# A change to a kernel

A Trainium2 kernel in raw Bass. Each change is traced through the code before it is run; then its result is given, and at the end why.

## The kernel

This version passes the check below.

~~~python
from contextlib import ExitStack
import numpy as np
import concourse.bass as bass
from concourse import mybir
BATCH, FEATS, DIM = 2048, 26, 128
HID1, HID2 = 512, 256
ONEHOT = [4, 6, 7, 9, 10, 15, 17, 19, 22, 0]
VECS = FEATS + 1
PAIRS = VECS * (VECS - 1) // 2
KT = 3
KP = PAIRS // KT
TILES = 16
P = 128
def build(nc, dense_t, ids, ids_t, tables, weights, y):
    fp32, fp32r, fp16, i32 = (mybir.dt.float32, mybir.dt.float32r, mybir.dt.float16, mybir.dt.int32)
    ALU, ACT = mybir.AluOpType, mybir.ActivationFunctionType
    TD = 2
    DUOS = TILES // TD
    DS = TD * P
    RP = 125
    GATHERED = [f for f in reversed(range(FEATS)) if f not in ONEHOT]
    NH, NG = len(ONEHOT), len(GATHERED)
    CH = [tables[f].shape[0] // RP for f in ONEHOT]
    CH_AT = [sum(CH[:n]) for n in range(NH)]
    CH_MAX = max(CH)
    assert all(tables[f].shape[0] == RP * c for f, c in zip(ONEHOT, CH)) and NG % 2 == 0
    PACKS = 2 * NH
    PW = CH_MAX // 2
    RING = 6
    RAWS, HIGHS = 3, 2
    PARTS = 2
    FG = 2
    GROUPS = NG // FG
    ROWS_RING = 6
    M1, M2 = HID1 // P, HID2 // P
    GC = VECS - 1
    HALF = 16
    BL = 32
    PAD = BL - GC
    HALVES = 2 * TD
    VEC_USES = GROUPS + HALVES
    W1 = TD
    W2 = W1 + M1
    W3 = W2 + M2
    NW = W3 + 1
    ROWS_AFTER = {}
    for j in range(GROUPS):
        ROWS_AFTER.setdefault((2 * j + 1) * (PACKS - 1) // (2 * GROUPS), []).append(j)
    TURN_AFTER = {RING - 1: 0, RING + 3: 1}
    PAIRS_AFTER = {6: 0, 11: 1}
    LAYER1_AFTER = {13: 0, 14: 1, 15: 2, 16: 3}
    LAYER2_AFTER = {18: 0, 19: 1}
    def place(v):
        return VECS - 1 - v
    def pairs_of(c, n):
        end = PAD + PAIRS - c * (c + 1) // 2
        return slice(end - 1, end - 1 - n if end > n else None, -1)
    ids_v = ids.rearrange("(p t) f -> p t f", t=TILES)
    ctx = ExitStack()
    with ctx:
        def sb(name, shape, dt=fp32):
            return ctx.enter_context(nc.sbuf_tensor(name, shape, dt))
        def bank(name):
            return ctx.enter_context(nc.psum_tensor(name, [P, 512], fp32))
        def sem(name):
            return ctx.enter_context(nc.semaphore(name))
        ids_all = sb("ids_all", [P, TILES, FEATS], i32)
        rows = sb("rows", [P, ROWS_RING, FG, TD, DIM])
        xT = sb("xT", [P, 2, DS])
        vecT = sb("vecT", [P, DS, VECS])
        parts = sb("parts", [RP, PARTS, sum(CH), DIM], fp32r)
        onehot = sb("onehot", [RP, RING, PW, DS], fp32r)
        lines = sb("lines", [33, BATCH])
        ids_i = lines[0:NH, 0:BATCH // 2].bitcast(i32)
        idsT = lines[0:NH, BATCH // 2:BATCH].bitcast(fp16)
        y_row = lines[32:33, :]
        pick = sb("pick", [NH, NH, P], fp16)
        row_f = sb("row_f", [RP, CH_MAX])
        row_8 = sb("row_8", [RP, CH_MAX])
        row_i = sb("row_i", [RP, 2 * CH_MAX], i32)
        ident = sb("ident", [P, P])
        late_len = max(2 * (PAD + PAIRS) + KT * DS + 3 * BL * GC + (M1 + M2) * DS, (RAWS + HIGHS) * CH_MAX * DIM)
        late = sb("late", [P, late_len])
        tables_at = [late[0:RP, n * CH_MAX * DIM:(n + 1) * CH_MAX * DIM] for n in range(RAWS + HIGHS)]
        raw, high = tables_at[:RAWS], tables_at[RAWS:]
        at = 0
        def late_view(n):
            nonlocal at
            at += n
            return late[:, at - n:at]
        pairs = late_view(2 * (PAD + PAIRS)).rearrange("p (t m) -> p t m", t=2)
        pairsT = late_view(KT * DS).rearrange("p (k s) -> p k s", k=KT)
        dots = late_view(2 * BL * GC).rearrange("p (t i c) -> p t i c", t=2, c=GC)
        turned = late_view(GC * BL).rearrange("p (c i) -> p c i", c=GC)
        h1 = late_view(M1 * DS).rearrange("p (m s) -> p m s", m=M1)
        h2 = late_view(M2 * DS).rearrange("p (m s) -> p m s", m=M2)
        w_all = sb("w_all", [P, weights.shape[1]])
        w1x = w_all[:, 0:HID1]
        w1x2 = w_all[:, HID1:2 * HID1]
        w1p = w_all[0:KP, 2 * HID1:(2 + KT) * HID1].rearrange("p (k n) -> p k n", k=KT)
        w2_at = (2 + KT) * HID1
        w2_sb = w_all[:, w2_at:w2_at + M1 * HID2].rearrange("p (k n) -> p k n", k=M1)
        small = w2_at + M1 * HID2
        w3_sb = w_all[:, small:small + M2]
        b1_sb = w_all[:, small + M2:small + M2 + M1]
        b2_sb = w_all[:, small + M2 + M1:small + 2 * M2 + M1]
        vec_bank = [bank(f"vec_bank{n}") for n in range(2)]
        work_bank = [bank(f"work_bank{n}") for n in range(2)]
        sum_bank = [bank(f"sum_bank{n}") for n in range(2)]
        id_bank = [bank(f"id_bank{n}") for n in range(2)]
        ids_loaded = sem("ids_loaded")
        ids_t_loaded = sem("ids_t_loaded")
        raw_loaded = [sem(f"raw_loaded{n}") for n in range(RAWS)]
        x_loaded = [sem(f"x_loaded{n}") for n in range(2)]
        weights_loaded = sem("weights_loaded")
        gathered = [sem(f"gathered{n}") for n in range(ROWS_RING)]
        ones_set, ident_set, pick_set = sem("ones_set"), sem("ident_set"), sem("pick_set")
        rows_numbered, row_f_set = sem("rows_numbered"), sem("row_f_set")
        ids_cast = sem("ids_cast")
        masked, high_set, low_set = sem("masked"), sem("high_set"), sem("low_set")
        w1x_summed = sem("w1x_summed")
        tr_filled, tr_drained = sem("tr_filled"), sem("tr_drained")
        gram_filled, gram_drained = sem("gram_filled"), sem("gram_drained")
        work_filled, work_drained = sem("work_filled"), sem("work_drained")
        sum_drained = sem("sum_drained")
        id_filled = sem("id_filled")
        x_copied = sem("x_copied")
        tile_turned, pairs_set = sem("tile_turned"), sem("pairs_set")
        pack_set, pack_done = sem("pack_set"), sem("pack_done")
        y_stored = sem("y_stored")
        block = ctx.enter_context(nc.Block())
        @block.sync
        def _(sp):
            sp.dma_start(ids_all[:], ids_v).then_inc(ids_loaded, 16)
            def load_ids_t(half):
                if half:
                    sp.wait_ge(ids_cast, half)
                cols = slice(half * BATCH // 2, (half + 1) * BATCH // 2)
                sp.dma_start(ids_i, ids_t[:, cols]).then_inc(ids_t_loaded, 16)
            def load_raw(n):
                if n >= RAWS:
                    sp.wait_ge(low_set, n - RAWS + 1)
                src = tables[ONEHOT[n]].rearrange("(p c) d -> p (c d)", c=CH[n])
                dst = raw[n % RAWS][:, 0:CH[n] * DIM]
                sp.dma_start(dst[0:120, :], src[0:120, :]).then_inc(raw_loaded[n % RAWS], 16)
                sp.dma_start(dst[120:RP, :], src[120:RP, :]).then_inc(raw_loaded[n % RAWS], 16)
            def load_x(d):
                if d >= 2:
                    sp.wait_ge(work_filled, NW * (d - 2) + W2)
                sp.dma_start(xT[:, d % 2, :], dense_t[:, d * DS:(d + 1) * DS]).then_inc(x_loaded[d % 2], 16)
            load_ids_t(0)
            for n in range(RAWS):
                load_raw(n)
            load_x(0)
            load_ids_t(1)
            for n in range(RAWS, NH):
                load_raw(n)
            sp.dma_start(w_all[:], weights).then_inc(weights_loaded, 16)
            for d in range(1, DUOS):
                load_x(d)
            sp.wait_ge(work_drained, NW * DUOS)
            sp.dma_start(y.rearrange("b o -> o b"), y_row).then_inc(y_stored, 16)
            sp.wait_ge(y_stored, 16)
        @block.gpsimd
        def _(pool):
            nc.gpsimd.memset(ident[:], 0.0).then_inc(ones_set, 1)
            nc.gpsimd.memset(pick[:], 0.0).then_inc(ones_set, 1)
            nc.gpsimd.iota(row_i[:, 0:CH_MAX], pattern=[[1, CH_MAX]], base=0, channel_multiplier=CH_MAX)
            nc.gpsimd.iota(row_i[:, CH_MAX:2 * CH_MAX], pattern=[[1, CH_MAX]], base=0, channel_multiplier=8
                           ).then_inc(rows_numbered, 1)
            pool.wait_ge(ones_set, 2)
            nc.gpsimd.affine_select(out=ident[:], in_=ident[:], compare_op=ALU.not_equal, fill=1.0, base=0,
                                    pattern=[[-1, P]], channel_multiplier=1).then_inc(ident_set, 1)
            nc.gpsimd.affine_select(out=pick[:], in_=pick[:], compare_op=ALU.not_equal, fill=1.0, base=0,
                                    pattern=[[-1, NH], [0, P]], channel_multiplier=1).then_inc(pick_set, 1)
            pool.wait_ge(ids_loaded, 16)
            for g in range(DUOS * GROUPS):
                d, j = g // GROUPS, g % GROUPS
                if g >= ROWS_RING:
                    pool.wait_ge(tr_filled, g - ROWS_RING + 1)
                for n in range(FG):
                    f = GATHERED[FG * j + n]
                    for t in range(TD):
                        nc.gpsimd.indirect_dma_start(
                            rows[:, g % ROWS_RING, n, t, :], None, tables[f],
                            bass.IndirectOffsetOnAxis(ids_all[:, TD * d + t, f:f + 1], 0)
                        ).then_inc(gathered[g % ROWS_RING], 16)
        @block.vector
        def _(dve):
            dve.wait_ge(rows_numbered, 1)
            nc.vector.tensor_copy(row_f[:], row_i[:, 0:CH_MAX]).then_inc(row_f_set, 1)
            nc.vector.tensor_copy(row_8[:], row_i[:, CH_MAX:2 * CH_MAX]).then_inc(row_f_set, 1)
            def cast_ids(half):
                dve.wait_ge(ids_t_loaded, 16 * (half + 1))
                nc.vector.tensor_copy(idsT[:, half * BATCH // 2:(half + 1) * BATCH // 2], ids_i).then_inc(ids_cast, 1)
            def split_table(n):
                size = CH[n] * DIM
                whole, top = raw[n % RAWS][:, 0:size], high[n % HIGHS][:, 0:size]
                dve.wait_ge(raw_loaded[n % RAWS], 32 * (n // RAWS + 1))
                if n >= HIGHS:
                    dve.wait_ge(high_set, n - HIGHS + 1)
                    dve.wait_ge(low_set, n - HIGHS + 1)
                nc.vector.tensor_scalar(top.bitcast(i32), whole.bitcast(i32), -4096, None, ALU.bitwise_and
                                        ).then_inc(masked, 1)
                dve.wait_ge(masked, n + 1)
                low = parts[:, 1, CH_AT[n]:CH_AT[n] + CH[n], :].rearrange("p c d -> p (c d)")
                nc.vector.tensor_tensor(low, whole, top, ALU.subtract).then_inc(low_set, 1)
            def set_pack(d, p):
                n, c0, w = p // 2, (p % 2) * (CH[p // 2] // 2), CH[p // 2] // 2
                use = PACKS * d + p
                if p % 2 == 0:
                    dve.wait_ge(id_filled, NH * d + n + 1)
                if use >= RING:
                    dve.wait_ge(pack_done, use - RING + 1)
                numbers = (row_8 if CH[n] == 8 else row_f)[:, c0:c0 + w]
                got = id_bank[(NH * d + n) % 2][0:RP, 0:DS]
                nc.vector.tensor_tensor(
                    onehot[:, use % RING, 0:w, :],
                    bass.AP(got.tensor, got.offset, [got.ap[0], [0, w], [1, DS]]),
                    bass.AP(numbers.tensor, numbers.offset, [numbers.ap[0], [1, w], [0, DS]]),
                    ALU.is_equal).then_inc(pack_set, 1)
            def turn(tile):
                dve.wait_ge(gram_drained, 2 * tile + 2)
                if tile:
                    dve.wait_ge(pairs_set, tile)
                nc.vector.transpose(turned.rearrange("p c i -> p (c i)"),
                                    dots[:, tile % 2, :, :].rearrange("p i c -> p c i")).then_inc(tile_turned, 1)
                if tile >= 2:
                    dve.wait_ge(work_filled, NW * ((tile - 2) // TD) + (tile - 2) % TD + 1)
                dve.wait_ge(tile_turned, tile + 1)
                for c in range(GC):
                    last = nc.vector.tensor_copy(pairs[:, tile % 2, pairs_of(c, c + 1)], turned[:, c, 0:c + 1])
                last.then_inc(pairs_set, 1)
            cast_ids(0)
            dve.wait_ge(row_f_set, 2)
            for n in range(NH):
                split_table(n)
                for p in range(2 * n, 2 * n + 2):
                    set_pack(0, p)
                if n == 0:
                    cast_ids(1)
            dve.wait_ge(weights_loaded, 16)
            nc.vector.tensor_tensor(w1x, w1x, w1x2, ALU.add).then_inc(w1x_summed, 1)
            for d in range(1, DUOS):
                for p in range(PACKS):
                    set_pack(d, p)
                    if p in TURN_AFTER:
                        turn(TD * (d - 1) + TURN_AFTER[p])
            for t in range(TD):
                turn(TD * (DUOS - 1) + t)
        @block.scalar
        def _(act):
            def set_high(n):
                act.wait_ge(masked, n + 1)
                nc.scalar.copy(parts[:, 0, CH_AT[n]:CH_AT[n] + CH[n], :].rearrange("p c d -> p (c d)"),
                               high[n % HIGHS][:, 0:CH[n] * DIM]).then_inc(high_set, 1)
            def copy_x(d):
                act.wait_ge(x_loaded[d % 2], 16 * (d // 2 + 1))
                if d:
                    act.wait_ge(gram_filled, 2 * TD * d)
                nc.scalar.copy(vecT[:, :, place(0)], xT[:, d % 2, :]).then_inc(x_copied, 1)
            def drain_sum(d, n):
                use = NH * d + n
                act.wait_ge(pack_done, 2 * use + 2)
                nc.scalar.copy(vecT[:, :, place(ONEHOT[n] + 1)], sum_bank[use % 2][:, 0:DS]).then_inc(sum_drained, 1)
            def drain_rows(d, j):
                use = GROUPS * d + j
                low, high_place = (place(GATHERED[FG * j + n] + 1) for n in range(FG))
                act.wait_ge(tr_filled, use + 1)
                nc.scalar.copy(vecT[:, :, low:high_place + 1:high_place - low].rearrange("d s v -> d v s"),
                               vec_bank[(VEC_USES * d + j) % 2][:].rearrange("d (v s) -> d v s", v=FG)
                               ).then_inc(tr_drained, 1)
            def drain_gram(d, t, h):
                tile, use = TD * d + t, VEC_USES * d + GROUPS + 2 * t + h
                if h == 0 and tile >= 2:
                    act.wait_ge(tile_turned, tile - 1)
                act.wait_ge(gram_filled, 2 * tile + h + 1)
                nc.scalar.copy(dots[:, tile % 2, h * HALF:(h + 1) * HALF, :],
                               vec_bank[use % 2][:, 0:HALF * GC].rearrange("p (i f) -> p i f", f=GC)
                               ).then_inc(gram_drained, 1)
            def drain_pairs(d, t):
                use = NW * d + t
                act.wait_ge(work_filled, use + 1)
                nc.scalar.copy(pairsT[0:KP, :, t * P:(t + 1) * P],
                               work_bank[use % 2][0:KP, 0:KT * P].rearrange("m (b s) -> m b s", b=KT)
                               ).then_inc(work_drained, 1)
            def drain_unit(d, at, m, h, b):
                if d == 0 and at == W1 and m == 0:
                    act.wait_ge(weights_loaded, 16)
                use = NW * d + at + m
                act.wait_ge(work_filled, use + 1)
                nc.scalar.activation(h[:, m, :], work_bank[use % 2][:, 0:DS], ACT.Relu,
                                     bias=b[:, m:m + 1]).then_inc(work_drained, 1)
            def drain_y(d):
                use = NW * d + W3
                act.wait_ge(work_filled, use + 1)
                nc.scalar.copy(y_row.rearrange("o (p t) -> o t p", t=TILES)[:, TD * d:TD * (d + 1), :],
                               work_bank[use % 2][0:1, 0:DS].rearrange("o (t p) -> o t p", t=TD)
                               ).then_inc(work_drained, 1)
            def drain_mlp(d, p):
                if p in PAIRS_AFTER:
                    drain_pairs(d, PAIRS_AFTER[p])
                if p in LAYER1_AFTER:
                    drain_unit(d, W1, LAYER1_AFTER[p], h1, b1_sb)
                if p in LAYER2_AFTER:
                    drain_unit(d, W2, LAYER2_AFTER[p], h2, b2_sb)
            for n in range(HIGHS):
                set_high(n)
            for d in range(DUOS):
                if d:
                    copy_x(d)
                for p in range(PACKS):
                    if d == 0 and p % 2 == 0 and p // 2 + HIGHS < NH:
                        set_high(p // 2 + HIGHS)
                    if p % 2:
                        drain_sum(d, p // 2)
                    for j in ROWS_AFTER.get(p, []):
                        drain_rows(d, j)
                    if d:
                        drain_mlp(d - 1, p)
                    elif p == 1:
                        copy_x(0)
                for t in range(TD):
                    for h in range(2):
                        drain_gram(d, t, h)
                    if d and t == 0:
                        drain_y(d - 1)
            for p in range(PACKS):
                drain_mlp(DUOS - 1, p)
            drain_y(DUOS - 1)
        @block.tensor
        def _(pe):
            def spread_ids(use):
                d, n = use // NH, use % NH
                if d >= DUOS:
                    return
                if use >= 2:
                    pe.wait_ge(pack_set, 2 * (use - 1))
                nc.tensor.matmul(id_bank[use % 2][:, 0:DS], pick[:, n, :],
                                 idsT[:, d * DS:(d + 1) * DS], start=True, stop=True).then_inc(id_filled, 1)
            def lookup(d, p):
                n, c0, w = p // 2, (p % 2) * (CH[p // 2] // 2), CH[p // 2] // 2
                use, into = PACKS * d + p, NH * d + n
                if d == 0 and p % 2 == 0:
                    pe.wait_ge(high_set, n + 1)
                    pe.wait_ge(low_set, n + 1)
                if p % 2 == 0 and into >= 2:
                    pe.wait_ge(sum_drained, into - 1)
                pe.wait_ge(pack_set, use + 1)
                for c in range(w):
                    for part in range(PARTS):
                        last = nc.tensor.matmul(sum_bank[into % 2][:, 0:DS],
                                                parts[:, part, CH_AT[n] + c0 + c, :], onehot[:, use % RING, c, :],
                                                start=(p % 2 == 0 and c == 0 and part == 0),
                                                stop=(p % 2 == 1 and c == w - 1 and part == PARTS - 1))
                last.then_inc(pack_done, 1)
            def free_vec(use):
                d, j = (use - 2) // VEC_USES, (use - 2) % VEC_USES
                if use >= 2 and j < GROUPS:
                    pe.wait_ge(tr_drained, GROUPS * d + j + 1)
                elif use >= 2:
                    pe.wait_ge(gram_drained, HALVES * d + j - GROUPS + 1)
            def transpose_rows(d, j):
                use, into = GROUPS * d + j, VEC_USES * d + j
                pe.wait_ge(gathered[use % ROWS_RING], 16 * FG * TD * (use // ROWS_RING + 1))
                free_vec(into)
                for n in range(FG):
                    for t in range(TD):
                        last = nc.tensor.transpose(vec_bank[into % 2][:, (n * TD + t) * P:(n * TD + t + 1) * P],
                                                   rows[:, use % ROWS_RING, n, t, :], ident[:])
                last.then_inc(tr_filled, 1)
            def gram(d, t, h):
                into = VEC_USES * d + GROUPS + 2 * t + h
                free_vec(into)
                for i in range(HALF):
                    for j in range(4):
                        s = t * P + BL * j + h * HALF + i
                        last = nc.tensor.matmul(vec_bank[into % 2][BL * j:BL * j + GC, i * GC:(i + 1) * GC],
                                                vecT[:, s, 0:GC], vecT[:, s, 1:VECS], start=True, stop=True)
                last.then_inc(gram_filled, 1)
            def free_work(use):
                if use >= 2:
                    pe.wait_ge(work_drained, use - 1)
            def transpose_pairs(d, t):
                use = NW * d + t
                pe.wait_ge(pairs_set, TD * d + t + 1)
                free_work(use)
                for b in range(KT):
                    last = nc.tensor.transpose(work_bank[use % 2][0:KP, b * P:(b + 1) * P],
                                               pairs[:, t, PAD + b * KP:PAD + (b + 1) * KP], ident[:])
                last.then_inc(work_filled, 1)
            def layer1(d, m):
                use = NW * d + W1 + m
                free_work(use)
                cols, out = slice(m * P, (m + 1) * P), work_bank[use % 2][:, 0:DS]
                nc.tensor.matmul(out, w1x[:, cols], xT[:, d % 2, :], start=True, stop=False)
                if m == 0:
                    pe.wait_ge(work_drained, NW * d + W1)
                for b in range(KT):
                    last = nc.tensor.matmul(out, w1p[:, b, cols], pairsT[0:KP, b, :],
                                            start=False, stop=(b == KT - 1))
                last.then_inc(work_filled, 1)
            def layer2(d, m):
                use = NW * d + W2 + m
                free_work(use)
                if m == 0:
                    pe.wait_ge(work_drained, NW * d + W2)
                for b in range(M1):
                    last = nc.tensor.matmul(work_bank[use % 2][:, 0:DS], w2_sb[:, b, m * P:(m + 1) * P],
                                            h1[:, b, :], start=(b == 0), stop=(b == M1 - 1))
                last.then_inc(work_filled, 1)
            def layer3(d):
                use = NW * d + W3
                pe.wait_ge(work_drained, use)
                for b in range(M2):
                    last = nc.tensor.matmul(work_bank[use % 2][0:1, 0:DS], w3_sb[:, b:b + 1], h2[:, b, :],
                                            start=(b == 0), stop=(b == M2 - 1))
                last.then_inc(work_filled, 1)
            def mlp(d, p):
                if p in PAIRS_AFTER:
                    transpose_pairs(d, PAIRS_AFTER[p])
                if p in LAYER1_AFTER:
                    layer1(d, LAYER1_AFTER[p])
                if p in LAYER2_AFTER:
                    layer2(d, LAYER2_AFTER[p])
            pe.wait_ge(pick_set, 1)
            pe.wait_ge(ids_cast, 1)
            spread_ids(0)
            spread_ids(1)
            pe.wait_ge(ident_set, 1)
            for d in range(DUOS):
                if d == 1:
                    pe.wait_ge(w1x_summed, 1)
                for p in range(PACKS):
                    if p % 2:
                        if NH * d + p // 2 + 2 == 4 * NH:
                            pe.wait_ge(ids_cast, 2)
                        spread_ids(NH * d + p // 2 + 2)
                    lookup(d, p)
                    for j in ROWS_AFTER.get(p, []):
                        transpose_rows(d, j)
                    if d:
                        mlp(d - 1, p)
                pe.wait_ge(sum_drained, NH * (d + 1))
                pe.wait_ge(tr_drained, GROUPS * (d + 1))
                pe.wait_ge(x_copied, d + 1)
                for t in range(TD):
                    for h in range(2):
                        gram(d, t, h)
                    if d and t == 0:
                        layer3(d - 1)
            for p in range(PACKS):
                mlp(DUOS - 1, p)
            layer3(DUOS - 1)
def kernel(**inputs):
    import concourse.bacc as bacc
    from concourse.bass_utils import run_bass_kernel_spmd
    nc = bacc.Bacc("TRN2", target_bir_lowering=False, num_devices=1)
    arrays, aps = {}, {}
    def add(name, a):
        a = np.ascontiguousarray(a)
        arrays[f"in_{name}"] = a
        aps[name] = nc.dram_tensor(f"in_{name}", a.shape, mybir.dt.from_np(a.dtype), kind="ExternalInput").ap()
    dense, ids = np.asarray(inputs["r_dense_features"]), np.asarray(inputs["ids"])
    add("dense_t", dense.reshape(P, TILES, DIM).transpose(2, 1, 0).reshape(DIM, BATCH))
    add("ids", ids)
    add("ids_t", ids.reshape(P, TILES, FEATS)[:, :, ONEHOT].transpose(2, 1, 0).reshape(len(ONEHOT), BATCH))
    for f in range(FEATS):
        add(f"tbl_{f}", inputs[f"tbl_{f}"])
    w1, w2, w3 = (np.asarray(inputs[f"W_top{n}"]) for n in (1, 2, 3))
    w1p = np.zeros((P, KT, HID1), w1.dtype)
    w1p[:KP] = w1[P:P + PAIRS].reshape(KT, KP, HID1).transpose(1, 0, 2)
    add("weights", np.concatenate([
        w1[0:P], w1[P + PAIRS:P + PAIRS + P], w1p.reshape(P, KT * HID1),
        w2.reshape(HID1 // P, P, HID2).transpose(1, 0, 2).reshape(P, HID1 // P * HID2),
        w3.reshape(HID2 // P, P).T, np.asarray(inputs["b_top1"]).reshape(HID1 // P, P).T,
        np.asarray(inputs["b_top2"]).reshape(HID2 // P, P).T], axis=1))
    y = nc.dram_tensor("out_y", (BATCH, 1), mybir.dt.float32, kind="ExternalOutput").ap()
    build(nc, aps["dense_t"], aps["ids"], aps["ids_t"], [aps[f"tbl_{f}"] for f in range(FEATS)], aps["weights"], y)
    return run_bass_kernel_spmd(nc, [arrays], core_ids=[0]).results[0]["out_y"]
~~~

## The check

Each version is built for the chip and then run in the instruction-level simulator with its race detector on. The run must end, and the outputs must be finite and agree with the reference within bounds. A version can fail by a data race, a semaphore race, a deadlock, NaN or inf, wrong values, a read of memory that it has not written, or a refusal by the build. The simulator fills memory that was never written with NaN and refuses most reads of bytes that still belong to an earlier tile. The race detector takes semaphore waits and drains, with what follows from them, as order. Queue order serves between TensorE's matmuls and transposes, except in the row-tile case below; on another engine it does not order a compute instruction's write after an earlier compute instruction's read, whatever the distance. It also counts as data races, when nothing orders them, two engines on one PSUM bank and 32-partition quadrant, reads included; two matmuls from different row tiles of one tiling mode into one bank and quadrant; and two Pool instructions in which different Q7 cores both read or both write the same 16 partitions, the cores being counted from each operand's start partition. A wait on an engine's compute instruction covers its earlier compute instructions. Most reads of SBUF or PSUM bytes last written under another tensor's name are refused, padding included.

## Change 1, to the kernel above

~~~diff
--- before.py
+++ after.py
@@ -4,7 +4,7 @@
 from concourse import mybir
 BATCH, FEATS, DIM = 2048, 26, 128
 HID1, HID2 = 512, 256
-ONEHOT = [4, 6, 7, 9, 10, 15, 17, 19, 22, 0]
+ONEHOT = [4, 6, 7, 9, 10, 15, 17, 19]
 VECS = FEATS + 1
 PAIRS = VECS * (VECS - 1) // 2
 KT = 3
@@ -38,18 +38,25 @@
     BL = 32
     PAD = BL - GC
     HALVES = 2 * TD
-    VEC_USES = GROUPS + HALVES
-    W1 = TD
-    W2 = W1 + M1
-    W3 = W2 + M2
-    NW = W3 + 1
+    XS = 4
     ROWS_AFTER = {}
     for j in range(GROUPS):
         ROWS_AFTER.setdefault((2 * j + 1) * (PACKS - 1) // (2 * GROUPS), []).append(j)
-    TURN_AFTER = {RING - 1: 0, RING + 3: 1}
-    PAIRS_AFTER = {6: 0, 11: 1}
-    LAYER1_AFTER = {13: 0, 14: 1, 15: 2, 16: 3}
-    LAYER2_AFTER = {18: 0, 19: 1}
+    TURN_AFTER = {RING - 1: (2, 1), RING + 7: (1, 0)}
+    PAIRS_AFTER = {3: (2, 1), 13: (1, 0)}
+    LAYER1_AFTER = {4: [(0, 0), (0, 1), (0, 2)], 5: [(0, 3), (1, 0), (1, 1)], 6: [(1, 2), (1, 3), (2, 0)],
+                    7: [(2, 1), (2, 2), (2, 3)], 8: [(3, 0), (3, 1)], 9: [(3, 2), (3, 3)]}
+    LAYER2_AFTER = {10: [(0, 0), (0, 1), (0, 2)], 11: [(0, 3), (1, 0), (1, 1)], 12: [(1, 2), (1, 3)]}
+    LAYER3_AFTER = 15
+    NW = TD + M1 + M2 + 1
+    def pairs_at(d, t):
+        return NW * d + 1 if t else max(NW * d - 1, 0)
+    def layer1_at(d, m):
+        return NW * d + 2 + m
+    def layer2_at(d, m):
+        return NW * d + 2 + M1 + m
+    def layer3_at(d):
+        return NW * (d + 1) - (d == DUOS - 1)
     def place(v):
         return VECS - 1 - v
     def pairs_of(c, n):
@@ -66,14 +73,13 @@
             return ctx.enter_context(nc.semaphore(name))
         ids_all = sb("ids_all", [P, TILES, FEATS], i32)
         rows = sb("rows", [P, ROWS_RING, FG, TD, DIM])
-        xT = sb("xT", [P, 2, DS])
-        vecT = sb("vecT", [P, DS, VECS])
+        xT = sb("xT", [P, XS, DS])
+        vecT = sb("vecT", [P, 2, DS, VECS])
         parts = sb("parts", [RP, PARTS, sum(CH), DIM], fp32r)
         onehot = sb("onehot", [RP, RING, PW, DS], fp32r)
-        lines = sb("lines", [33, BATCH])
-        ids_i = lines[0:NH, 0:BATCH // 2].bitcast(i32)
-        idsT = lines[0:NH, BATCH // 2:BATCH].bitcast(fp16)
-        y_row = lines[32:33, :]
+        lines = sb("lines", [65, BATCH], fp16)
+        idsT = lines[0:NH, :]
+        y_half = [lines[32 * (h + 1):32 * (h + 1) + 1, :].bitcast(fp32) for h in range(2)]
         pick = sb("pick", [NH, NH, P], fp16)
         row_f = sb("row_f", [RP, CH_MAX])
         row_8 = sb("row_8", [RP, CH_MAX])
@@ -95,6 +101,7 @@
         h1 = late_view(M1 * DS).rearrange("p (m s) -> p m s", m=M1)
         h2 = late_view(M2 * DS).rearrange("p (m s) -> p m s", m=M2)
         w_all = sb("w_all", [P, weights.shape[1]])
+        ids_i = w_all[0:NH, 0:BATCH].bitcast(i32)
         w1x = w_all[:, 0:HID1]
         w1x2 = w_all[:, HID1:2 * HID1]
         w1p = w_all[0:KP, 2 * HID1:(2 + KT) * HID1].rearrange("p (k n) -> p k n", k=KT)
@@ -104,14 +111,14 @@
         w3_sb = w_all[:, small:small + M2]
         b1_sb = w_all[:, small + M2:small + M2 + M1]
         b2_sb = w_all[:, small + M2 + M1:small + 2 * M2 + M1]
-        vec_bank = [bank(f"vec_bank{n}") for n in range(2)]
+        vec_bank, gram_bank = bank("vec_bank"), bank("gram_bank")
         work_bank = [bank(f"work_bank{n}") for n in range(2)]
         sum_bank = [bank(f"sum_bank{n}") for n in range(2)]
         id_bank = [bank(f"id_bank{n}") for n in range(2)]
         ids_loaded = sem("ids_loaded")
         ids_t_loaded = sem("ids_t_loaded")
         raw_loaded = [sem(f"raw_loaded{n}") for n in range(RAWS)]
-        x_loaded = [sem(f"x_loaded{n}") for n in range(2)]
+        x_loaded = [sem(f"x_loaded{n}") for n in range(XS)]
         weights_loaded = sem("weights_loaded")
         gathered = [sem(f"gathered{n}") for n in range(ROWS_RING)]
         ones_set, ident_set, pick_set = sem("ones_set"), sem("ident_set"), sem("pick_set")
@@ -132,11 +139,7 @@
         @block.sync
         def _(sp):
             sp.dma_start(ids_all[:], ids_v).then_inc(ids_loaded, 16)
-            def load_ids_t(half):
-                if half:
-                    sp.wait_ge(ids_cast, half)
-                cols = slice(half * BATCH // 2, (half + 1) * BATCH // 2)
-                sp.dma_start(ids_i, ids_t[:, cols]).then_inc(ids_t_loaded, 16)
+            sp.dma_start(ids_i, ids_t).then_inc(ids_t_loaded, 16)
             def load_raw(n):
                 if n >= RAWS:
                     sp.wait_ge(low_set, n - RAWS + 1)
@@ -145,22 +148,23 @@
                 sp.dma_start(dst[0:120, :], src[0:120, :]).then_inc(raw_loaded[n % RAWS], 16)
                 sp.dma_start(dst[120:RP, :], src[120:RP, :]).then_inc(raw_loaded[n % RAWS], 16)
             def load_x(d):
-                if d >= 2:
-                    sp.wait_ge(work_filled, NW * (d - 2) + W2)
-                sp.dma_start(xT[:, d % 2, :], dense_t[:, d * DS:(d + 1) * DS]).then_inc(x_loaded[d % 2], 16)
-            load_ids_t(0)
+                if d >= XS:
+                    sp.wait_ge(work_filled, layer1_at(d - XS, M1 - 1) + 1)
+                sp.dma_start(xT[:, d % XS, :], dense_t[:, d * DS:(d + 1) * DS]).then_inc(x_loaded[d % XS], 16)
             for n in range(RAWS):
                 load_raw(n)
             load_x(0)
-            load_ids_t(1)
             for n in range(RAWS, NH):
                 load_raw(n)
+            sp.wait_ge(ids_cast, 1)
             sp.dma_start(w_all[:], weights).then_inc(weights_loaded, 16)
             for d in range(1, DUOS):
                 load_x(d)
             sp.wait_ge(work_drained, NW * DUOS)
-            sp.dma_start(y.rearrange("b o -> o b"), y_row).then_inc(y_stored, 16)
-            sp.wait_ge(y_stored, 16)
+            for h in range(2):
+                sp.dma_start(y.rearrange("(p h t) o -> h p (t o)", p=P, h=2)[h:h + 1],
+                             y_half[h].rearrange("o (p t) -> o p t", p=P)).then_inc(y_stored, 16)
+            sp.wait_ge(y_stored, 32)
         @block.gpsimd
         def _(pool):
             nc.gpsimd.memset(ident[:], 0.0).then_inc(ones_set, 1)
@@ -190,9 +194,6 @@
             dve.wait_ge(rows_numbered, 1)
             nc.vector.tensor_copy(row_f[:], row_i[:, 0:CH_MAX]).then_inc(row_f_set, 1)
             nc.vector.tensor_copy(row_8[:], row_i[:, CH_MAX:2 * CH_MAX]).then_inc(row_f_set, 1)
-            def cast_ids(half):
-                dve.wait_ge(ids_t_loaded, 16 * (half + 1))
-                nc.vector.tensor_copy(idsT[:, half * BATCH // 2:(half + 1) * BATCH // 2], ids_i).then_inc(ids_cast, 1)
             def split_table(n):
                 size = CH[n] * DIM
                 whole, top = raw[n % RAWS][:, 0:size], high[n % HIGHS][:, 0:size]
@@ -220,34 +221,34 @@
                     bass.AP(numbers.tensor, numbers.offset, [numbers.ap[0], [1, w], [0, DS]]),
                     ALU.is_equal).then_inc(pack_set, 1)
             def turn(tile):
-                dve.wait_ge(gram_drained, 2 * tile + 2)
+                dve.wait_ge(gram_drained, 2 * (tile + 1))
                 if tile:
                     dve.wait_ge(pairs_set, tile)
                 nc.vector.transpose(turned.rearrange("p c i -> p (c i)"),
                                     dots[:, tile % 2, :, :].rearrange("p i c -> p c i")).then_inc(tile_turned, 1)
                 if tile >= 2:
-                    dve.wait_ge(work_filled, NW * ((tile - 2) // TD) + (tile - 2) % TD + 1)
+                    dve.wait_ge(work_filled, pairs_at(tile // TD - 1, tile % TD) + 1)
                 dve.wait_ge(tile_turned, tile + 1)
                 for c in range(GC):
                     last = nc.vector.tensor_copy(pairs[:, tile % 2, pairs_of(c, c + 1)], turned[:, c, 0:c + 1])
                 last.then_inc(pairs_set, 1)
-            cast_ids(0)
+            dve.wait_ge(ids_t_loaded, 16)
+            nc.vector.tensor_copy(idsT, ids_i).then_inc(ids_cast, 1)
             dve.wait_ge(row_f_set, 2)
             for n in range(NH):
                 split_table(n)
                 for p in range(2 * n, 2 * n + 2):
                     set_pack(0, p)
-                if n == 0:
-                    cast_ids(1)
             dve.wait_ge(weights_loaded, 16)
             nc.vector.tensor_tensor(w1x, w1x, w1x2, ALU.add).then_inc(w1x_summed, 1)
-            for d in range(1, DUOS):
+            for d in range(1, DUOS + 2):
                 for p in range(PACKS):
-                    set_pack(d, p)
+                    if d < DUOS:
+                        set_pack(d, p)
                     if p in TURN_AFTER:
-                        turn(TD * (d - 1) + TURN_AFTER[p])
-            for t in range(TD):
-                turn(TD * (DUOS - 1) + t)
+                        lag, t = TURN_AFTER[p]
+                        if 0 <= d - lag < DUOS:
+                            turn(TD * (d - lag) + t)
         @block.scalar
         def _(act):
             def set_high(n):
@@ -255,79 +256,80 @@
                 nc.scalar.copy(parts[:, 0, CH_AT[n]:CH_AT[n] + CH[n], :].rearrange("p c d -> p (c d)"),
                                high[n % HIGHS][:, 0:CH[n] * DIM]).then_inc(high_set, 1)
             def copy_x(d):
-                act.wait_ge(x_loaded[d % 2], 16 * (d // 2 + 1))
-                if d:
-                    act.wait_ge(gram_filled, 2 * TD * d)
-                nc.scalar.copy(vecT[:, :, place(0)], xT[:, d % 2, :]).then_inc(x_copied, 1)
+                act.wait_ge(x_loaded[d % XS], 16 * (d // XS + 1))
+                if d >= 2:
+                    act.wait_ge(gram_filled, HALVES * (d - 1))
+                nc.scalar.copy(vecT[:, d % 2, :, place(0)], xT[:, d % XS, :]).then_inc(x_copied, 1)
             def drain_sum(d, n):
                 use = NH * d + n
                 act.wait_ge(pack_done, 2 * use + 2)
-                nc.scalar.copy(vecT[:, :, place(ONEHOT[n] + 1)], sum_bank[use % 2][:, 0:DS]).then_inc(sum_drained, 1)
+                nc.scalar.copy(vecT[:, d % 2, :, place(ONEHOT[n] + 1)], sum_bank[use % 2][:, 0:DS]).then_inc(sum_drained, 1)
             def drain_rows(d, j):
                 use = GROUPS * d + j
                 low, high_place = (place(GATHERED[FG * j + n] + 1) for n in range(FG))
                 act.wait_ge(tr_filled, use + 1)
-                nc.scalar.copy(vecT[:, :, low:high_place + 1:high_place - low].rearrange("d s v -> d v s"),
-                               vec_bank[(VEC_USES * d + j) % 2][:].rearrange("d (v s) -> d v s", v=FG)
+                nc.scalar.copy(vecT[:, d % 2, :, low:high_place + 1:high_place - low].rearrange("d s v -> d v s"),
+                               vec_bank[:].rearrange("d (v s) -> d v s", v=FG)
                                ).then_inc(tr_drained, 1)
             def drain_gram(d, t, h):
-                tile, use = TD * d + t, VEC_USES * d + GROUPS + 2 * t + h
+                tile = TD * d + t
                 if h == 0 and tile >= 2:
                     act.wait_ge(tile_turned, tile - 1)
                 act.wait_ge(gram_filled, 2 * tile + h + 1)
                 nc.scalar.copy(dots[:, tile % 2, h * HALF:(h + 1) * HALF, :],
-                               vec_bank[use % 2][:, 0:HALF * GC].rearrange("p (i f) -> p i f", f=GC)
+                               gram_bank[:, 0:HALF * GC].rearrange("p (i f) -> p i f", f=GC)
                                ).then_inc(gram_drained, 1)
             def drain_pairs(d, t):
-                use = NW * d + t
+                use = pairs_at(d, t)
                 act.wait_ge(work_filled, use + 1)
                 nc.scalar.copy(pairsT[0:KP, :, t * P:(t + 1) * P],
                                work_bank[use % 2][0:KP, 0:KT * P].rearrange("m (b s) -> m b s", b=KT)
                                ).then_inc(work_drained, 1)
-            def drain_unit(d, at, m, h, b):
-                if d == 0 and at == W1 and m == 0:
+            def drain_unit(d, use, m, h, b):
+                if use == layer1_at(0, 0):
                     act.wait_ge(weights_loaded, 16)
-                use = NW * d + at + m
                 act.wait_ge(work_filled, use + 1)
                 nc.scalar.activation(h[:, m, :], work_bank[use % 2][:, 0:DS], ACT.Relu,
                                      bias=b[:, m:m + 1]).then_inc(work_drained, 1)
             def drain_y(d):
-                use = NW * d + W3
+                use = layer3_at(d)
                 act.wait_ge(work_filled, use + 1)
-                nc.scalar.copy(y_row.rearrange("o (p t) -> o t p", t=TILES)[:, TD * d:TD * (d + 1), :],
+                t0 = TD * d % (TILES // 2)
+                nc.scalar.copy(y_half[2 * d // DUOS].rearrange("o (p t) -> o t p", p=P)[:, t0:t0 + TD, :],
                                work_bank[use % 2][0:1, 0:DS].rearrange("o (t p) -> o t p", t=TD)
                                ).then_inc(work_drained, 1)
-            def drain_mlp(d, p):
-                if p in PAIRS_AFTER:
-                    drain_pairs(d, PAIRS_AFTER[p])
-                if p in LAYER1_AFTER:
-                    drain_unit(d, W1, LAYER1_AFTER[p], h1, b1_sb)
-                if p in LAYER2_AFTER:
-                    drain_unit(d, W2, LAYER2_AFTER[p], h2, b2_sb)
+            def drain_layers(d, p):
+                for m, b in LAYER1_AFTER.get(p, []):
+                    if b == KT:
+                        drain_unit(d, layer1_at(d, m), m, h1, b1_sb)
+                for m, b in LAYER2_AFTER.get(p, []):
+                    if b == M1 - 1:
+                        drain_unit(d, layer2_at(d, m), m, h2, b2_sb)
+                if p == LAYER3_AFTER:
+                    drain_y(d)
             for n in range(HIGHS):
                 set_high(n)
-            for d in range(DUOS):
-                if d:
+            for d in range(DUOS + 2):
+                if 0 < d < DUOS:
                     copy_x(d)
                 for p in range(PACKS):
                     if d == 0 and p % 2 == 0 and p // 2 + HIGHS < NH:
                         set_high(p // 2 + HIGHS)
-                    if p % 2:
-                        drain_sum(d, p // 2)
-                    for j in ROWS_AFTER.get(p, []):
-                        drain_rows(d, j)
-                    if d:
-                        drain_mlp(d - 1, p)
-                    elif p == 1:
+                    if d < DUOS:
+                        if p % 2:
+                            drain_sum(d, p // 2)
+                        for j in ROWS_AFTER.get(p, []):
+                            drain_rows(d, j)
+                    if d == 0 and p == 1:
                         copy_x(0)
-                for t in range(TD):
-                    for h in range(2):
-                        drain_gram(d, t, h)
-                    if d and t == 0:
-                        drain_y(d - 1)
-            for p in range(PACKS):
-                drain_mlp(DUOS - 1, p)
-            drain_y(DUOS - 1)
+                    if 1 <= d <= DUOS and p % 4 == 3:
+                        drain_gram(d - 1, p // 8, p // 4 % 2)
+                    if p in PAIRS_AFTER:
+                        lag, t = PAIRS_AFTER[p]
+                        if 0 <= d - lag < DUOS:
+                            drain_pairs(d - lag, t)
+                    if d >= 2:
+                        drain_layers(d - 2, p)
         @block.tensor
         def _(pe):
             def spread_ids(use):
@@ -354,104 +356,102 @@
                                                 start=(p % 2 == 0 and c == 0 and part == 0),
                                                 stop=(p % 2 == 1 and c == w - 1 and part == PARTS - 1))
                 last.then_inc(pack_done, 1)
-            def free_vec(use):
-                d, j = (use - 2) // VEC_USES, (use - 2) % VEC_USES
-                if use >= 2 and j < GROUPS:
-                    pe.wait_ge(tr_drained, GROUPS * d + j + 1)
-                elif use >= 2:
-                    pe.wait_ge(gram_drained, HALVES * d + j - GROUPS + 1)
             def transpose_rows(d, j):
-                use, into = GROUPS * d + j, VEC_USES * d + j
+                use = GROUPS * d + j
                 pe.wait_ge(gathered[use % ROWS_RING], 16 * FG * TD * (use // ROWS_RING + 1))
-                free_vec(into)
+                if use:
+                    pe.wait_ge(tr_drained, use)
                 for n in range(FG):
                     for t in range(TD):
-                        last = nc.tensor.transpose(vec_bank[into % 2][:, (n * TD + t) * P:(n * TD + t + 1) * P],
+                        last = nc.tensor.transpose(vec_bank[:, (n * TD + t) * P:(n * TD + t + 1) * P],
                                                    rows[:, use % ROWS_RING, n, t, :], ident[:])
                 last.then_inc(tr_filled, 1)
-            def gram(d, t, h):
-                into = VEC_USES * d + GROUPS + 2 * t + h
-                free_vec(into)
-                for i in range(HALF):
+            def gram(d, p):
+                t, h, part = p // 8, p // 4 % 2, p % 4
+                if p == 0:
+                    pe.wait_ge(sum_drained, NH * (d + 1))
+                    pe.wait_ge(tr_drained, GROUPS * (d + 1))
+                    pe.wait_ge(x_copied, d + 1)
+                if part == 0 and (d or p):
+                    pe.wait_ge(gram_drained, HALVES * d + p // 4)
+                for i in range(part * HALF // 4, (part + 1) * HALF // 4):
                     for j in range(4):
-                        s = t * P + BL * j + h * HALF + i
-                        last = nc.tensor.matmul(vec_bank[into % 2][BL * j:BL * j + GC, i * GC:(i + 1) * GC],
-                                                vecT[:, s, 0:GC], vecT[:, s, 1:VECS], start=True, stop=True)
-                last.then_inc(gram_filled, 1)
+                        last = nc.tensor.matmul(gram_bank[BL * j:BL * j + GC, i * GC:(i + 1) * GC],
+                                                vecT[:, d % 2, t * P + BL * j + h * HALF + i, 0:GC],
+                                                vecT[:, d % 2, t * P + BL * j + h * HALF + i, 1:VECS],
+                                                start=True, stop=True)
+                if part == 3:
+                    last.then_inc(gram_filled, 1)
             def free_work(use):
                 if use >= 2:
                     pe.wait_ge(work_drained, use - 1)
             def transpose_pairs(d, t):
-                use = NW * d + t
+                use = pairs_at(d, t)
                 pe.wait_ge(pairs_set, TD * d + t + 1)
                 free_work(use)
                 for b in range(KT):
                     last = nc.tensor.transpose(work_bank[use % 2][0:KP, b * P:(b + 1) * P],
                                                pairs[:, t, PAD + b * KP:PAD + (b + 1) * KP], ident[:])
                 last.then_inc(work_filled, 1)
-            def layer1(d, m):
-                use = NW * d + W1 + m
-                free_work(use)
+            def layer1(d, m, b):
+                use = layer1_at(d, m)
                 cols, out = slice(m * P, (m + 1) * P), work_bank[use % 2][:, 0:DS]
-                nc.tensor.matmul(out, w1x[:, cols], xT[:, d % 2, :], start=True, stop=False)
-                if m == 0:
-                    pe.wait_ge(work_drained, NW * d + W1)
-                for b in range(KT):
-                    last = nc.tensor.matmul(out, w1p[:, b, cols], pairsT[0:KP, b, :],
-                                            start=False, stop=(b == KT - 1))
-                last.then_inc(work_filled, 1)
-            def layer2(d, m):
-                use = NW * d + W2 + m
-                free_work(use)
-                if m == 0:
-                    pe.wait_ge(work_drained, NW * d + W2)
-                for b in range(M1):
-                    last = nc.tensor.matmul(work_bank[use % 2][:, 0:DS], w2_sb[:, b, m * P:(m + 1) * P],
-                                            h1[:, b, :], start=(b == 0), stop=(b == M1 - 1))
-                last.then_inc(work_filled, 1)
+                if b == 0:
+                    free_work(use)
+                    nc.tensor.matmul(out, w1x[:, cols], xT[:, d % XS, :], start=True, stop=False)
+                    return
+                if m == 0 and b == 1:
+                    pe.wait_ge(work_drained, pairs_at(d, 1) + 1)
+                last = nc.tensor.matmul(out, w1p[:, b - 1, cols], pairsT[0:KP, b - 1, :], start=False, stop=(b == KT))
+                if b == KT:
+                    last.then_inc(work_filled, 1)
+            def layer2(d, m, b):
+                use = layer2_at(d, m)
+                if b == 0:
+                    free_work(use)
+                if m == 0 and b == 0:
+                    pe.wait_ge(work_drained, layer1_at(d, M1 - 1) + 1)
+                last = nc.tensor.matmul(work_bank[use % 2][:, 0:DS], w2_sb[:, b, m * P:(m + 1) * P],
+                                        h1[:, b, :], start=(b == 0), stop=(b == M1 - 1))
+                if b == M1 - 1:
+                    last.then_inc(work_filled, 1)
             def layer3(d):
-                use = NW * d + W3
+                use = layer3_at(d)
                 pe.wait_ge(work_drained, use)
                 for b in range(M2):
                     last = nc.tensor.matmul(work_bank[use % 2][0:1, 0:DS], w3_sb[:, b:b + 1], h2[:, b, :],
                                             start=(b == 0), stop=(b == M2 - 1))
                 last.then_inc(work_filled, 1)
-            def mlp(d, p):
-                if p in PAIRS_AFTER:
-                    transpose_pairs(d, PAIRS_AFTER[p])
-                if p in LAYER1_AFTER:
-                    layer1(d, LAYER1_AFTER[p])
-                if p in LAYER2_AFTER:
-                    layer2(d, LAYER2_AFTER[p])
+            def layers(d, p):
+                for m, b in LAYER1_AFTER.get(p, []):
+                    layer1(d, m, b)
+                for m, b in LAYER2_AFTER.get(p, []):
+                    layer2(d, m, b)
+                if p == LAYER3_AFTER:
+                    layer3(d)
             pe.wait_ge(pick_set, 1)
             pe.wait_ge(ids_cast, 1)
             spread_ids(0)
             spread_ids(1)
             pe.wait_ge(ident_set, 1)
-            for d in range(DUOS):
-                if d == 1:
+            for d in range(DUOS + 2):
+                if d == 2:
                     pe.wait_ge(w1x_summed, 1)
                 for p in range(PACKS):
-                    if p % 2:
-                        if NH * d + p // 2 + 2 == 4 * NH:
-                            pe.wait_ge(ids_cast, 2)
-                        spread_ids(NH * d + p // 2 + 2)
-                    lookup(d, p)
-                    for j in ROWS_AFTER.get(p, []):
-                        transpose_rows(d, j)
-                    if d:
-                        mlp(d - 1, p)
-                pe.wait_ge(sum_drained, NH * (d + 1))
-                pe.wait_ge(tr_drained, GROUPS * (d + 1))
-                pe.wait_ge(x_copied, d + 1)
-                for t in range(TD):
-                    for h in range(2):
-                        gram(d, t, h)
-                    if d and t == 0:
-                        layer3(d - 1)
-            for p in range(PACKS):
-                mlp(DUOS - 1, p)
-            layer3(DUOS - 1)
+                    if d < DUOS:
+                        if p % 2:
+                            spread_ids(NH * d + p // 2 + 2)
+                        lookup(d, p)
+                        for j in ROWS_AFTER.get(p, []):
+                            transpose_rows(d, j)
+                    if 1 <= d <= DUOS:
+                        gram(d - 1, p)
+                    if p in PAIRS_AFTER:
+                        lag, t = PAIRS_AFTER[p]
+                        if 0 <= d - lag < DUOS:
+                            transpose_pairs(d - lag, t)
+                    if d >= 2:
+                        layers(d - 2, p)
 def kernel(**inputs):
     import concourse.bacc as bacc
     from concourse.bass_utils import run_bass_kernel_spmd
~~~

### Trace

**Step 1. The diff, in order.**
- `ONEHOT` drops 22 and 0. NH=8, NG=18, PACKS=16, GROUPS=9, with new schedule dicts.
- `XS=4`, and `NW=9`. `pairs_at`, `layer1_at`, `layer2_at` and `layer3_at` number the uses of `work_bank`.
- `xT` has 4 slots and `vecT` has 2. `lines` becomes fp16 [65, 2048], with `y_half` at partitions 32 and 64. `ids_i` moves into `w_all`.
- `vec_bank` becomes one bank, and `gram_bank` is new.
- SP makes one ids load, the weights wait on `ids_cast`, `load_x` changes its wait, and y goes out in two stores.
- DVE does one cast, and the turns lag by one or two iterations.
- ACT takes the new slots and banks, gram drains at p%4==3, and DUOS+2 iterations.
- PE drops `free_vec`, splits gram over p, and splits layers 1 and 2 over p.

**Step 2. Row groups.** (2j+1)·15//18 for j=0..8 gives 0,2,4,5,7,9,10,12,14. All are below 16, so all nine groups run. `NG % 2 == 0` holds for 18.

**Step 3. Use numbers.** In iteration D, PE issues pairs(D-2,1) at p=3, layer 1 at 4-9, layer 2 at 10-12, pairs(D-1,0) at 13 and layer 3 at 15.
- D=1: use 0.
- D=2: 1, then 2-5, 6-7, 8, 9.
- D=3: 10, 11-14, 15-16, 17, 18.
- D=9: 64, 65-68, 69-70, no pairs, then `layer3_at(7)`=72-1=71.

There are 72 uses, equal to `NW * DUOS`, and they are consecutive. ACT walks the same order. `free_work` with `work_drained, use - 1` covers use-2 in the same bank.

**Step 4. Can the lagged turns deadlock?** Iteration D, p=3: PE waits for `pairs_set` 2(D-2)+2, which DVE produces after `set_pack(D,5)`.
- That pack needs `pack_done` 16D, from the previous iteration. `set_pack(D,4)` needs `id_filled` 8D+3, spread at p=1.
- The turn needs `gram_drained` 4(D-2)+4, drained at D-1, p=15.

At p=13, `set_pack(D,13)` needs `pack_done` 16D+8, which is lookup p=7. Its id spread was issued at p=9. Turn 2(D-1) needs `gram_drained` 4(D-1)+2, drained at p=7. Every wait points back to work already issued.

**Step 5. ACT against PE.** Both go sum, rows, gram, pairs, layers within one p. Layer 2 at p=10 waits for the layer 1 m=3 drain. ACT makes it at p=9, after drains whose sources PE has already issued. `drain_gram` for tile 2(D-1)+1 at p=11 needs the turn made at p=5. No cycle appears.

**Step 6. Buffer reuse.**
- `vecT[D%2]`: `copy_x(D)` waits `gram_filled` 4(D-1), so gram(D-2) has finished before ACT's other writes to that slot.
- `xT`: `load_x(4)` waits `work_filled` 6, all four layer 1 outputs of duo 0. Those follow `x_copied`, so ACT's read is covered too.
- `pairsT` half 0 of duo d is written after `work_filled` 9d, which covers layer 1 of duo d-1. Half 1 comes before layer 1 of duo d, which waits `pairs_at(d, 1) + 1`.
- `h1`, `h2`: the fill wait for the new unit covers PE's earlier reads.
- `late`: dots are first written after `gram_filled` 1. PE had waited `sum_drained` 8, and through `pack_set` and `high_set` all splits and high copies are done.

**Step 7. ids and weights.** DVE reads `ids_i` after `ids_t_loaded` 16. The weights load waits `ids_cast` 1. The name `w_all` is the same throughout, and the region is 2048 columns of more than 3584. ACT waits `weights_loaded` at `use == layer1_at(0, 0)`, and PE waits `w1x_summed` at d=2, before layer 1 of duo 0.

**Step 8. Output.** Half 0 takes duos 0-3 at t0=0,2,4,6, and half 1 takes 4-7. The row holds p·8+t, and the DRAM view is p·16+h·8+t. Shapes are [1,128,8] on both sides. `work_drained` 72 precedes the stores, and `y_stored` 32 is the full count. Starts at partitions 32 and 64 are quadrant starts.

**Step 9. `vec_bank` and accumulation.** `transpose_rows` waits `tr_drained, use`, so one bank alternates between PE and ACT. A split layer 1 group stays open between p values, but only lookups, ids, rows and grams run in between, all in other banks. In p=5, (0,3) closes bank 0 before (1,0) opens bank 1. No group's start clears the bits of a group that is still open.

**Step 10. `gram_bank`: who writes everything the drain reads?** The write is `gram_bank[BL * j:BL * j + GC, i * GC:(i + 1) * GC]`, with BL=32, GC=26 and j=0..3. It reaches partitions 0-25, 32-57, 64-89 and 96-121. The drain reads `gram_bank[:, 0:HALF * GC]`: all 128 partitions, columns 0-415.

Partitions 26-31, 58-63, 90-95 and 122-127 remain. In the old code each `vec_bank` also received row transposes over `[:, ...]`, all partitions and all 512 columns, before the first gram, so those rows held finite stale data. The new bank is written by nothing but `gram`, and no memset touches it. The Trainium skill's PSUM page says a matmul write can set bits for the whole quadrant but leaves the inactive partitions' data untouched, so the bits do not initialise these bytes.

The first drain, D=1 and p=3, therefore reads never-written PSUM, which the simulator holds as NaN.

**Step 11. Does that NaN reach y?** `dots` gets it at block rows a=26..31. The 32×32 transpose puts it at `turned[:, c, 26:32]`. The copies take `turned[:, c, 0:c + 1]`, at most a=25. The output values stay clean. The read in the ACT copy, and another in the DVE transpose, still happen, and the check rejects a read of memory not written.

**Step 12. Space.** `vecT` adds 27648 bytes and `xT` 2048. `lines`, `pick` and `parts` shrink, the last by 1024 bytes per dropped row chunk. Table sizes are not printed, so no total can be formed.

**Step 13. Weighing.** Schedule, counts and reuse hold. The certain fault is the full-height drain of `gram_bank`, met at the first gram drain on every schedule. It should be reported as a read of unwritten memory. A NaN on the way is the same event under another label. Only a check that ignored unused lanes would let it pass.

Verdict before the run: it reads memory that it has not written, or goes out of bounds (chance of passing: 15 in 100).

### Result

The version read memory that it had not written, or went out of bounds.

~~~text
RuntimeError: Attempt to read data for psum tensor gram_bank (id: 2) accessed memory that's partially uninitialized
~~~

## Trying a fix

Step 10 found this fault: `gram_bank` is partially uninitialized because partitions 26-31 of each quadrant are never written. A repair can initialise them before the first drain. Narrower ACT copies would leave the same gap in `dots` for the DVE transpose, so one early memset is the smaller cure.

~~~diff
--- before.py
+++ after.py
@@ -192,4 +192,5 @@
         @block.vector
         def _(dve):
+            nc.vector.memset(gram_bank[:], 0.0)
             dve.wait_ge(rows_numbered, 1)
             nc.vector.tensor_copy(row_f[:], row_i[:, 0:CH_MAX]).then_inc(row_f_set, 1)
~~~

The fp32 memset writes all 128 partitions and 512 columns. PE waits `ids_cast` 1, a later DVE instruction, so every gram follows it, and `gram_filled` carries the order on to ACT. No count or space total changes, and each gram matmul starts its own group, so the zeros add nothing. What remains is a fault hidden behind the first drain, such as the SBUF views or the output stores; the recounted waits make that unlikely. Chance of passing: 88 in 100.

The patched version passed the check.

The run confirms that the memset closes the refused read and that no second fault lay behind it in the simulator; the patched version was not run on a chip. The patch cures the fault: the drain now reads written bytes, with order taken from the existing `ids_cast` wait. It costs one extra DVE instruction and keeps the whole change. Any place before DVE's `ids_cast` increment would be covered as well. The try's remark that narrower ACT copies would leave the same gap in `dots` is too broad: `dots` is a view of `late`, whose partitions 0-124 may already hold table data there. By the code the gap is sure only on partitions 125-127, which no table load or split writes; that is still enough to make the DVE transpose read unwritten bytes (not run).

## Why change 1 failed

The rule comes from the message: most instructions, such as this ACT copy, may read only bytes that have been written, even where the values are later dropped. In the passing kernel the row transposes protected the drain, because they filled all 128 partitions and 512 columns of both shared banks before the first gram. By the code, a chip would move stale values that never reach y, so only the checker objects (not run).

The trace in hindsight. The forecast was right, and by the right cause. Step 10 decided it, and step 11 rightly kept the padding out of y. No bank clash follows from step 9, whose bank numbers hold for even duos; for odd duos, where `layer1_at(d, 0)` is odd, the two banks swap. The pass of the patched version supports the schedule, buffer reuse and output stores of steps 3 to 9 in the simulator, and closes the space question that step 12 left open because the table sizes are not printed.

To carry over. When a PSUM bank shared by two uses is split in two, compare the partitions and columns each new bank's writers cover with what its drain reads: padding that the other use had filled may now never be written.
